# A change to a kernel

A Trainium2 kernel in raw Bass. Each change is traced through the code before it is run; then its result is given, and at the end why.

## The inputs

From the reference program:

~~~python
kernel_name = 'mk_xattn_seq_d4_seqx_r4_88f8f2'
~~~

The reference program's inputs, by name, type and shape:

~~~text
x: float32 [32, 128, 1024]
ctx_4096: float32 [32, 128, 1024]
mask_Bx1x4096_ff1: float32 [32, 1, 1024]
L0_xattn_W_in: float32 [384, 128]
L0_xattn_b_in: float32 [384]
L0_xattn_W_out: float32 [128, 128]
L0_xattn_b_out: float32 [128]
L1_xattn_Wq: float32 [1024, 1024]
L1_xattn_Aq: float32 [1024, 16]
L1_xattn_Bq: float32 [16, 1024]
L1_xattn_Wk: float32 [1024, 256]
L1_xattn_Ak: float32 [1024, 16]
L1_xattn_Bk: float32 [16, 256]
L1_xattn_Wv: float32 [1024, 256]
L1_xattn_Av: float32 [1024, 16]
L1_xattn_Bv: float32 [16, 256]
L1_xattn_Wo: float32 [1024, 1024]
L1_xattn_Ao: float32 [1024, 16]
L1_xattn_Bo: float32 [16, 1024]
L2_xattn_W_in: float32 [384, 128]
L2_xattn_b_in: float32 [384]
L2_xattn_W_out: float32 [128, 128]
L2_xattn_b_out: float32 [128]
L3_xattn_W1: float32 [6, 6]
L3_xattn_g1: float32 [6]
L3_xattn_b1: float32 [6]
L3_xattn_W2: float32 [3, 6]
L3_xattn_g2: float32 [3]
L3_xattn_b2: float32 [3]
L3_xattn_W3: float32 [1, 3]
L3_xattn_g3: float32 [1]
L3_xattn_b3: float32 [1]
~~~

## The kernel

This version passes the check below. Parts that the changes do not touch are left out, as marked.

~~~python
import numpy as np
import concourse.bass as bass
from concourse import mybir
from contextlib import ExitStack
B, C, T = 32, 128, 1024
H0, CHUNK = 8, 64
D0 = C // H0
NH, NKV = 32, 8
HD = T // NH
R = 16
LORA = 32.0 / 16.0
KNN = 30
# ... lines 13 to 15 left out
P = 128
NT = T // P
KC = T // P
ROUNDS = 4
PAIRS = NT * KNN
PIECES, PW = 5, PAIRS // 5
# ... lines 22 to 28 left out
def program(nc, x_in, ctx_in, mask_in, w_in, b_qkv, w_out, wq, wk, wv, wo, at, bq, bk, bv, bo,
            mlp_k, consts, out, NB=B):
    f32, u32, bf16 = mybir.dt.float32, mybir.dt.uint32, mybir.dt.bfloat16
    ALU, ACT, AX = mybir.AluOpType, mybir.ActivationFunctionType, mybir.AxisListType
    TOTAL = NB * PAIRS
# ... lines 34 to 42 stand in the diff
    NCH = COLS // CW
    PCH = PCOLS // CW
    stack = ExitStack()
    with stack:
        def sb(name, shape, dt=f32):
            return stack.enter_context(nc.sbuf_tensor(name, shape, dt))
        def sem(name):
            return stack.enter_context(nc.semaphore(name))
        table_dram = nc.dram_tensor("x3T_scratch", [NB, T, C], f32).ap()
# ... lines 52 to 58 stand in the diff
        Wq = arena[:, o:o + KC * T].rearrange("p (k n) -> p k n", k=KC); o += KC * T
        Wo = arena[:, o:o + KC * T].rearrange("p (k n) -> p k n", k=KC); o += KC * T
        Wk = arena[:, o:o + KC * 256].rearrange("p (k n) -> p k n", k=KC); o += KC * 256
        Wv = arena[:, o:o + KC * 256].rearrange("p (k n) -> p k n", k=KC); o += KC * 256
        tab_flat = arena[:, o:o + NT * C]
        o += NT * C
        xxrow = arena[:, o:o + T]; o += T
        SPARE = o
        o = 3 * B * PAIRS
        ctx = arena[:, o:o + T]
        X0 = arena[:, o + T:o + 2 * T]
        X1 = sb("X1", [P, T])
# ... lines 71 to 73 left out
        reg = sb("reg", [P, 3 * T + V1W + V2W])
        q_sb, kT = reg[:, 0:T], reg[:, T:2 * T]
        hT_flat = reg[:, 2 * T:3 * T]
        hT = hT_flat.rearrange("p (k n) -> p k n", k=KC)
        tab = hT_flat.rearrange("p (t r) -> p t r", t=NT)
        q1 = kT
        V1 = reg[:, 3 * T:3 * T + V1W].rearrange("p (h d) -> p h d", d=HD + 1)
        V2 = reg[:, 3 * T + V1W:3 * T + V1W + V2W].rearrange("p (c e d) -> p c e d", e=2, d=VW)
        kexp = sb("kexp", [P, 2048])
        OT = sb("OT", [P, T])
        ctxT = sb("ctxT", [P, NT, P])
        S01 = sb("S01", [P, 2 * T])
        S = [S01[:, n * T:(n + 1) * T] for n in range(2)]
        ET = sb("ET", [P, T])
# ... lines 88 to 91 left out
        roots_of = two(arena[:, SPARE:SPARE + 2 * PAIRS])
        sq_zy, factor = two(tab_flat[:, 0:2 * PAIRS]), two(tab_flat[:, 2 * PAIRS:4 * PAIRS])
        hyp, offset = sq_zy[:, 0, :], sq_zy[:, 1, :]
        pd01 = sb("pd01", [P, 2 * T])
        pd = [pd01[:, n * T:(n + 1) * T] for n in range(2)]
        gat = sb("gat", [P, 4 * T])
        OHW = OHROWS * 2 * P
        oh = [gat[:, :].bitcast(bf16)[:, n * OHW:(n + 1) * OHW] for n in range(NOH)]
        k1_plain = gat[:, 4 * T - 256:4 * T]
# ... lines 101 to 107 left out
        maskT = sb("maskT", [P, T])
# ... lines 109 to 123 left out
        WL = [sb(f"WL{n}", [P, 4 * P]) for n in range(2)]
        bL = sb("bL", [P, 2, 4])
        bqs = sb("bqs", [P, 2])
        bof = sb("bof", [P, 2])
        con = sb("con", [P, consts.shape[1]])
        ident = con[:, 0:128]
        parity = con[:, 128:130]
        ones96 = con[:, 130:226]
        iota_p = con[:, 226:227]
        blockmask = con[:, 227:231]
        headmask = con[:, 231:235]
        pairmask = con[:, 235:237]
        negone = con[:, 237:238]
        eps = con[:, 238:239]
        neg_part = con[96:102, 239:240]
        iota64 = con[:, 243:307]
# ... lines 140 to 148 left out
        LROWS = [slice(64 * r, 64 * r + R) for r in range(2)]
        loraA = [reg[rows, 0:3072] for rows in LROWS]
        loraO = [kexp[rows, 0:1024] for rows in LROWS]
        loraB = [gat[rows, 0:2560] for rows in LROWS]
        def pb(name, n):
            return stack.enter_context(nc.psum_tensor(name, [P, 512 * n], f32))
        SC = [pb("SCA", 2), pb("SCB", 2)]
        TP = pb("TP", 2)
        PD = pb("PD", 1)
        MISC = pb("MISC", 1)
        w_ld, lora_ps, lora_done, bo_ps, prep_done = (sem(n) for n in (
            "w_ld", "lora_ps", "lora_done", "bo_ps", "prep_done"))
        lora_ld = sem("lora_ld")
        w1_ld = [sem(f"w1_ld{n}") for n in range(4)]
        ctx_ld, x_ld, mask_ld, x3_st, table_st, sph_st = (sem(n) for n in (
            "ctx_ld", "x_ld", "mask_ld", "x3_st", "table_st", "sph_st"))
# ... lines 165 to 174 left out
        kexp_done, exp_done, et_evac, ot_evac, std_done, tab_done, sqrt_done, atan_done = (sem(n) for n in (
            "kexp_done", "exp_done", "et_evac", "ot_evac", "std_done", "tab_done", "sqrt_done", "atan_done"))
# ... lines 177 to 186 left out
        bias_ready, side_ready = sem("bias_ready"), sem("side_ready")
# ... lines 188 to 191 left out
        part_ld = [sem(f"part_ld{q}") for q in range(PARTS)]
        mlp_ld, stat_in, stat_ps, tstd_done, coef_done, h3_st, att_ld, att_lin, att_in, att_exp = (sem(n) for n in (
            "mlp_ld", "stat_in", "stat_ps", "tstd_done", "coef_done", "h3_st", "att_ld", "att_lin", "att_in", "att_exp"))
        l1_ready, l1_seen, h1_lin, h1_done, l2_ready, h2_done, a2_lin, a2_done, l3_ready, l3_seen, h3_done = (
            sem(n) for n in ("l1_ready", "l1_seen", "h1_lin", "h1_done", "l2_ready", "h2_done", "a2_lin", "a2_done",
# ... lines 197 to 203 left out
        chan = lambda rows, n, width: arena[0:rows, bass.ds(n * width, width)]
        hstat = reg[:, 0:2 * 6 * NCH].rearrange("p (j n) -> p j n", j=2)
        MK = kexp[:, 0:mlp_k.shape[1]]
        o = 0
        k1 = MK[0:GR, o:o + 5 * 2 * GR].rearrange("p (a n) -> p a n", a=5); o += 5 * 2 * GR
        k2 = MK[0:GR, o:o + 2 * GR].rearrange("p (h n) -> p h n", h=2); o += 2 * GR
        k3 = MK[0:GR, o:o + G]; o += G
        group_mean = MK[0:GR, o:o + GR]; o += GR
        all_mean = MK[0:G, o:o + P]; o += P
        g1, b1, g2, b2, g3, b3 = (MK[:, o + a:o + b] for a, b in ((0, 2), (2, 4), (4, 5), (5, 6), (6, 7), (7, 8)))
        L1w = ET[0:GR, 0:2 * GR]
        act2 = [S[0], S[1], pd[0]]
# ... lines 216 to 224 stand in the diff
        BD = [free[0:GROWS, n * UC * 64:(n + 1) * UC * 64].rearrange("r (h p j l) -> r h p j l", h=2, p=32, l=LV)
              for n in range(2)]
        WT = [w.rearrange("p (l c j) -> p l c j", l=LV, j=4) for w in (free[:, 8192:12288], reg[:, 0:4096])]
        X3D = [w.rearrange("p (l c) -> p l c", l=LV) for w in (free[:, 12288:14336], kexp[:, :])]
# ... lines 229 to 231 left out
        x3b = [ctx, X0]
# ... lines 233 to 237 left out
        attT = [TP[0:GROWS, n * 512:n * 512 + 256] for n in range(2)]
        FIN = [PD, MISC]
        hmv = small[:, 0:4].rearrange("p (j s) -> p j s", j=2)
        stat, mean, tstd, dev = (small[:, o:o + 2] for o in (4, 6, 8, 10))
# ... lines 242 to 252 left out
        def settle(eng):
            eng.sem_inc(waited, 1)
        WCHUNKS = [(W, kc, w) for W, w in ((Wk, NKV * HD), (Wv, NKV * HD), (Wq, T), (Wo, T)) for kc in range(KC)]
        A_OF = [{id(Wq): a[:, 0:1024], id(Wk): a[:, 1024:2048], id(Wv): a[:, 2048:3072], id(Wo): o}
                for a, o in zip(loraA, loraO)]
        B_OF = [{id(Wq): b[:, 0:1024], id(Wk): b[:, 1024:1280], id(Wv): b[:, 1280:1536], id(Wo): b[:, 1536:2560]}
                for b in loraB]
# ... lines 260 to 265 stand in the diff
                sp.dma_start(loraO[r], at[3, :, :]).then_inc(lora_ld, 16)
                for (lo, hi), d in (((0, 1024), bq), ((1024, 1280), bk), ((1280, 1536), bv), ((1536, 2560), bo)):
# ... lines 268 to 282 stand in the diff
                sp.dma_start(lo_dram, loT[:, :]).then_inc(lo_st, 16)
                sp.dma_start(idx_dram[b, :, :], idT[:, :]).then_inc(id_st, 16)
                sp.wait_ge(lo_st, i * 16 + 16)
                sp.wait_ge(id_st, i * 16 + 16)
# ... lines 287 to 302 left out
            with sp.Fori(0, NB // 2) as pair:
# ... lines 304 to 311 left out
            for q in range(1, PARTS - 1):
# ... lines 313 to 318 left out
            load_part(sp, PARTS - 1)
            for q in range(PARTS):
                sp.wait_ge(l3_seen, (q + 1) * PCH // 2)
                sp.dma_start(h3_dram[q, :, :, :, :].rearrange("f g p w -> (f g) (p w)"),
                             arena[0:G, q * PCOLS:(q + 1) * PCOLS]).then_inc(h3_st, 16)
                sp.wait_ge(h3_st, 16 * (q + 1))
                for f in range(PIECES):
                    sp.dma_start(att_part(q).rearrange("p (b f w) -> p b f w", f=PIECES, w=PW)[:, :, f, :],
# ... lines 327 to 344 left out
            with sp.Fori(0, NB // 2 - 1) as pair:
# ... lines 346 to 356 left out
        def _(pool):
# ... lines 358 to 426 left out
            def tangents(i, part=None):
# ... lines 428 to 433 left out
                if part in (None, 0):
# ... lines 435 to 439 left out
                    G_.tensor_tensor(flag, sph[:, 1, :], sph[:, 2, :], ALU.mult).then_inc(div_in, 1)
# ... lines 441 to 450 left out
            def turn(i):
                pool.wait_ge(atan_done, i + 1)
                settle(pool)
                G_.tensor_tensor(sph[:, 1:3, :], sph[:, 1:3, :], factor, ALU.mult).then_inc(turn_step, 1)
# ... lines 455 to 457 left out
                G_.tensor_tensor(sph[:, 2, :], sph[:, 2, :], offset, ALU.add).then_inc(sph_done, 1)
                pool.wait_ge(sph_done, i + 2)
                settle(pool)
            def consume(i, n):
# ... lines 462 to 476 left out
                G_.tensor_tensor(crd[:, n * OHROWS:(n + 1) * OHROWS, :, :].rearrange("p k a c -> p (k a) c"),
                                 prod[:, :, 0, :], prod[:, :, 1, :], ALU.add).then_inc(crd_done, 1)
# ... lines 479 to 482 left out
            def rounds(i):
# ... lines 484 to 511 left out
                def blend(s, y):
# ... lines 513 to 517 left out
                    G_.tensor_tensor(y[:, :], y[:, :], maskT[:, :], ALU.mult).then_inc(blend_step, 1)
                    pool.wait_ge(blend_step, i * 2 + s + 1)
                    settle(pool)
                    G_.tensor_tensor(X1[:, :], X1[:, :], X0[:, :], ALU.add).then_inc((sum_done, res_done)[s], 1)
# ... lines 522 to 554 left out
            with pool.Fori(0, NB // 2) as pair:
# ... lines 556 to 566 left out
            def split(i, par, k):
# ... lines 568 to 576 left out
                step(G_.tensor_scalar(Lf[par], idl[par], 1.0 / HV, -(0.5 - 0.5 / HV), ALU.mult, ALU.add))
                step(G_.tensor_scalar(Lf[par], Lf[par], ROUNDER, None, ALU.add))
                step(G_.tensor_scalar(Lf[par], Lf[par], -ROUNDER, None, ALU.add))
                step(G_.tensor_scalar(Ltmp, Lf[par], -float(HV), None, ALU.mult))
                G_.tensor_tensor(Hf[par], Ltmp, idl[par], ALU.add).then_inc(lh_done, 1)
            with pool.Fori(0, NB // 2) as pair:
                for odd in range(2):
                    split(pair * 2 + odd, odd, pair)
# ... lines 585 to 605 stand in the diff
                    pe.wait_ge(*behind)
                if part < 2:
                    last = mm(PD[0:96, :], ones96, X0[:, part * 512:(part + 1) * 512], start=True, stop=True)
                else:
                    for t in range(NT):
                        last = mm(PD[:, t:t + 1], X0[:, t * P:(t + 1) * P], negone, start=True, stop=True)
                last.then_inc(xx_ready, 1)
            def distance(b, t, h, behind=None):
                if behind:
                    pe.wait_ge(*behind)
                if t == 0 and h == 0:
                    pe.wait_ge(xx_evac, b * 3 + 3)
                    pe.wait_ge(xx_parts, b + 1)
                    pe.wait_ge(ctx_ld, b * 16 + 16)
                mm(PD[:, :], ctx[:, t * P:(t + 1) * P], ctx[:, h * 512:(h + 1) * 512], start=True, stop=False)
# ... lines 621 to 628 stand in the diff
                for n, w in enumerate((lof, idxf)):
                    flat = w[:, :, :].rearrange("p t k -> p (t k)")
                    for half in range(2):
                        last = nc.tensor.transpose(MISC[0:GROWS, n * 256 + half * P:n * 256 + (half + 1) * P],
                                                   flat[:, half * GROWS:(half + 1) * GROWS], ident)
                last.then_inc(split_ready, 1)
            def fill(i, n, place, ahead=0):
                pe.wait_ge(oh_done, i * GROUPS + n + 1)
                pe.wait_ge(nb_used, i * GROUPS + n + 1 - ahead)
                for kk in range(OHROWS):
                    for half in range(2):
                        o = (2 * kk + half) * 3 * NT
                        for part in range(3):
                            last = mm(place[:, o:o + 3 * NT], oh[n % NOH][:, kk * 256 + half * P:kk * 256 + (half + 1) * P],
# ... lines 643 to 654 left out
            def rounds(i):
                def keys(s):
# ... lines 657 to 660 left out
                    for h in range(2):
                        last = mm(SC[1][:, h * 512:(h + 1) * 512], WL[s][:, 128:256], ctx[:, h * 512:(h + 1) * 512],
                                  start=True, stop=True)
                    last.then_inc(k_ready, 1)
                def queries(s):
# ... lines 666 to 669 left out
                    for h in range(2):
                        last = mm(SC[0][:, h * 512:(h + 1) * 512], WL[s][:, 0:128], ctx[:, h * 512:(h + 1) * 512],
                                  start=True, stop=True)
                    last.then_inc(q_ready, 1)
                def chunk_values(s):
                    pe.wait_ge(*((proj_evac, i * 2 + 1) if s else (oproj_used, i + 1)))
                    own = WL[s][:, 256:384].rearrange("p (q e d) -> p q e d", e=2, d=D0)
                    for n in range(T // CHUNK):
                        for h in range(2):
                            last = mm(TP[64 * h:64 * h + 64, n * 64:(n + 1) * 64],
                                      ctx[:, n * CHUNK:(n + 1) * CHUNK], own[:, :, h, :], start=True, stop=True)
                    last.then_inc(v_ready, 1)
                def turn_context():
                    pe.wait_ge(v2_evac, i * 2 + 1)
                    for t in range(NT):
                        last = nc.tensor.transpose(TP[:, t * P:(t + 1) * P], ctx[:, t * P:(t + 1) * P], ident)
                    last.then_inc(ctxT_ready, 1)
                def turn_hidden():
                    pe.wait_ge(v2_evac, i * 2 + 2)
                    pe.wait_ge(xl_done, i * 2 + 2)
                    for kc in range(KC):
                        last = nc.tensor.transpose(TP[:, kc * P:(kc + 1) * P], X1[:, kc * P:(kc + 1) * P], ident)
                    last.then_inc(hT_ready, 1)
                def full_keys():
                    pe.wait_ge(ctxT_evac, i + 1)
                    pe.wait_ge(et_evac, i * 24 + 12)
                    for c in range(2):
                        for kc in range(KC):
                            last = mm(SC[1][:, c * P:(c + 1) * P], Wk[:, kc, c * P:(c + 1) * P], ctxT[:, kc, :],
                                      start=(kc == 0), stop=(kc == KC - 1))
                    last.then_inc(k_ready, 1)
                def full_values():
                    pe.wait_ge(ctxT_evac, i + 1)
                    pe.wait_ge(et_evac, i * 24 + 12)
                    for kc in range(KC):
                        last = mm(SC[1][:, 512:768], ctxT[:, kc, :], Wv[:, kc, :], start=(kc == 0), stop=(kc == KC - 1))
# ... lines 706 to 714 left out
                def scores(s, g):
                    pe.wait_ge(et_evac, i * 24 + 8 * s + 2 * g + 2)
                    if s == 2:
# ... lines 718 to 720 left out
                        for b in range(2):
                            c = 2 * g + b
                            for half in range(2):
                                rows, o = slice(64 * half, 64 * half + 64), half * 512 + b * 256
# ... lines 725 to 740 left out
                    wide = kexp[:, (g % 2) * T:(g % 2 + 1) * T].rearrange("p (h t) -> p h t", h=4)
                    for j in range(4):
                        for half in range(2):
                            k = j ^ half
                            c, o, rows = 4 * g + k, half * 512 + (j // 2) * 256, slice(64 * half, 64 * half + 64)
# ... lines 746 to 932 left out
            with pe.Fori(0, NB // 2) as pair:
# ... lines 934 to 937 left out
            x3_half(NB, 1, (tab_done, NB * 2 + 1))
            split(NB)
            pe.wait_ge(split_evac, NB + 1)
# ... lines 941 to 953 stand in the diff
                pe.wait_ge(l1_seen, n + 1)
                first_layer(n, n % 2)
            for n in range(PCH - AHEAD, GROUPS):
                fill(NB, n, (MISC, PD)[n % 2], 1)
            def second_layer(n, u):
# ... lines 959 to 968 stand in the diff
                    pe.wait_ge(stat_in, 2 * l + n + 1)
                    if l < 2:
                        w = 2 - l
                        mm(PD[0:GR, 0:w], group_mean, stat[0:GR, 0:w], start=True, stop=True).then_inc(stat_ps, 1)
                    else:
# ... lines 974 to 991 stand in the diff
                for u in range(PCH // 2):
                    n = i * (PCH // 2) + u
                    pe.wait_ge(a2_done, n + 1)
                    pe.wait_ge(h3_done, n + 1)
                    for h in range(2):
                        last = mm(SC[u % 2][0:G, h * CW:(h + 1) * CW], k3, act2[u % 3][0:GR, h * CW:(h + 1) * CW],
# ... lines 998 to 1007 left out
            def chunk(i, c):
# ... lines 1009 to 1014 left out
                for p in range(16):
                    for h in range(2):
                        last = mm(SC[c % 2][64 * h:64 * h + 64, p * 64:(p + 1) * 64], A1[c % 2][:, h, p, :],
# ... lines 1018 to 1020 left out
            def final(i, par, k, half, piece):
# ... lines 1022 to 1027 left out
                for l in range(4 * piece, 4 * piece + 4):
                    for h in range(2):
                        last = mm(FIN[h][:, half * 256:(half + 1) * 256], X3D[par][64 * h:64 * h + 64, l, :],
# ... lines 1031 to 1065 left out
            with pe.Fori(0, (NB - 4) // 4) as four:
                for u in range(4):
                    aggregate(four * 4 + 2 + u, u % 2, four * 2 + 1 + u // 2)
            aggregate(NB - 2, 0, NB // 2 - 1)
            aggregate(NB - 1, 1, NB // 2 - 1, last=True)
# ... lines 1071 to 1080 stand in the diff
                    act.wait_ge(atan_in, b)
                if part < 2:
                    A(xxrow[0:96, part * 512:(part + 1) * 512], PD[0:96, :], ACT.Copy, scale=-0.5).then_inc(xx_evac, 1)
                else:
# ... lines 1085 to 1096 left out
            act.wait_ge(ctx_ld, 16)
            A(X0[:, :], ctx[:, :], ACT.Square).then_inc(sq_done, 1)
# ... lines 1099 to 1106 left out
            def rounds(i):
                def key_evacuate(s):
# ... lines 1109 to 1111 left out
                    A(kT, SC[1][:, :], ACT.Identity, bias=bL[:, s, 1:2]).then_inc(k_evac, 1)
                    act.wait_ge(k_evac, i * 3 + 2 * s + 1)
                def query_evacuate(s):
# ... lines 1115 to 1117 left out
                    A(q_sb, SC[0][:, :], ACT.Identity, bias=bqs[:, s:s + 1], scale=0.25).then_inc(q_evac, 1)
                def value_evacuate(s):
                    act.wait_ge(v_ready, i * 2 + s + 1)
                    for h in range(2):
                        rows = slice(64 * h, 64 * h + 64)
                        last = A(V2[rows, :, h, 0:D0], TP[rows, :].rearrange("p (c d) -> p c d", d=D0), ACT.Copy)
                    last.then_inc(v2_evac, 1)
                def expand(s, g):
                    act.wait_ge(scores_ready, i * 24 + 1 + max(0, 8 * s + 2 * g - 2))
                    for h in range(4):
                        o = (g % 2) * T + h * 256
                        last = A(kexp[:, o:o + 256], kT[:, g * 256:(g + 1) * 256], ACT.Copy, scale=headmask[:, h:h + 1])
                    last.then_inc(kexp_done, 1)
                def context_evacuate():
# ... lines 1132 to 1134 left out
                    A(ctxT[:, :, :].rearrange("p t c -> p (t c)"), TP[:, :], ACT.Copy).then_inc(ctxT_evac, 1)
                def hidden_evacuate():
                    act.wait_ge(table_st, i * 16 + 16)
                    act.wait_ge(hT_ready, i + 1)
                    A(hT_flat, TP[:, :], ACT.Copy).then_inc(hT_evac, 1)
                def full_key_evacuate():
                    act.wait_ge(k_ready, i * 3 + 2)
                    A(k1_plain, SC[1][:, 0:256], ACT.Copy).then_inc(k_evac, 1)
                    act.wait_ge(k_evac, i * 3 + 2)
                def full_value_evacuate():
                    act.wait_ge(v1_ready, i + 1)
                    A(V1[:, :, 0:HD], SC[1][:, 512:768].rearrange("p (h d) -> p h d", d=HD), ACT.Copy).then_inc(v1_evac, 1)
# ... lines 1147 to 1164 left out
                def evict(s, h):
# ... lines 1166 to 1168 left out
                    A(ET[:, o:o + 512], SC[h // 2 % 2][:, o:o + 512], ACT.Copy).then_inc(et_evac, 1)
# ... lines 1170 to 1188 left out
                def project_evacuate(s, y):
                    act.wait_ge(oproj_ready, i * 3 + s + 1)
                    A(y[:, :], TP[:, :], ACT.Identity, bias=bof[:, s:s + 1]).then_inc(proj_evac, 1)
# ... lines 1192 to 1202 left out
                def load_ahead():
                    act.wait_ge(pair_ready, i * 4 + 4)
                    act.dma_start(hT_flat, ctx_in[(i + 1) % NB, :, :]).then_inc(ahead_ld, 16)
                def load_context():
                    act.wait_ge(pd_evac, i * 16 + 16)
                    act.wait_ge(v_ready, i * 2 + 2)
                    act.dma_start(ctx[:, :], ctx_in[(i + 1) % NB, :, :]).then_inc(ctx_ld, 16)
# ... lines 1210 to 1353 left out
            act.sem_inc(h1_lin, 2)
            act.sem_inc(h3_done, 2)
            def norm_root(l, rows):
                act.wait_ge(stat_ps, 2 * l + 2)
                w = 2 if l == 0 else 1
                A(tstd[0:rows, 0:w], PD[0:rows, 0:w], ACT.Sqrt, bias=eps[0:rows, :]).then_inc(tstd_done, 1)
                act.wait_ge(coef_done, l + 2)
            norm_root(0, GR)
            with act.Fori(0, NCH // 2) as i:
                for u in range(2):
                    n = i * 2 + u
                    act.wait_ge(l1_ready, n + NCH + 1)
                    act.wait_ge(l2_ready, n + 1)
                    for h in range(2):
                        last = A(S[u][0:GR, h * CW:(h + 1) * CW], SC[u][0:GR, h * CW:(h + 1) * CW], ACT.Identity,
                                 scale=gain[0:GR, h:h + 1], bias=shift[0:GR, h:h + 1])
                    last.then_inc(h1_lin, 1)
            norm_root(1, GR)
            def second_norm(n, u):
                act.wait_ge(l3_ready, n + 1)
                settle(act)
                A(act2[u % 3][0:GR, :], chan(GR, n, 2 * CW), ACT.Identity,
                  scale=gain[0:GR, 2:3], bias=shift[0:GR, 2:3]).then_inc(a2_lin, 1)
            def logits(n, u):
                act.wait_ge(l3_ready, n + 4)
                settle(act)
                A(chan(G, n, 2 * CW), SC[u % 2][0:G, :], ACT.Copy).then_inc(h3_done, 1)
            def third_part(first, last):
                for u in range(PCH // 2):
                    if not last or u + 2 < PCH // 2:
# ... lines 1384 to 1387 left out
            if PARTS > 1:
                with act.Fori(0, PARTS - 1) as i:
                    third_part(i * (PCH // 2), False)
            third_part((PARTS - 1) * (PCH // 2), True)
            norm_root(2, P)
            act.wait_ge(att_ld, 16 * PIECES * PARTS)
            for q in range(PARTS):
# ... lines 1395 to 1398 left out
            for q in range(PARTS):
                exponentials(q)
            def blocks(i, v, part):
                half, w = v // 2, v % 2
                if part == 0:
                    act.wait_ge(ba_done, i * 2 + half + 5)
                    act.wait_ge(chunk_ready, i * 8 + 2 * v + 2)
                src = BA[half].rearrange("r (h p) l -> r h p l", h=2)[:, :, 32 * w:32 * w + 32, :]
                for j in (2 * part, 2 * part + 1):
                    last = A(BD[v % 2][:, :, :, j, :], src, ACT.Copy, scale=blockmask[0:GROWS, j:j + 1])
                if part:
                    last.then_inc(bd_done, 1)
            def columns(i, c):
# ... lines 1412 to 1415 left out
                A(WT[half][:, :, c % 4 * 16:c % 4 * 16 + 16, :].rearrange("p l c j -> p l (c j)"),
                  SC[c % 2][:, :].rearrange("p (n l) -> p l n", l=LV), ACT.Copy).then_inc(wt_done, 1)
            def aggregate(i, last=False):
                for v in (1, 2):
                    blocks(i, v, 0)
                    blocks(i, v, 1)
                    columns(i, 2 * v - 2)
                    columns(i, 2 * v - 1)
                blocks(i, 3, 0)
                columns(i, 4)
                blocks(i, 3, 1)
                columns(i, 5)
                if not last:
                    blocks(i + 1, 0, 0)
                    blocks(i + 1, 0, 1)
# ... lines 1431 to 1434 left out
            blocks(0, 0, 0)
            blocks(0, 0, 1)
            with act.Fori(0, NB // 4 - 1) as four:
# ... lines 1438 to 1443 left out
        def _(dve):
            V = nc.vector
            dve.sem_inc(nb_used, 1)
            dve.sem_inc(topk_done, 1)
            dve.sem_inc(oproj_used, 1)
            dve.sem_inc(xl_done, 1)
# ... lines 1450 to 1462 stand in the diff
                V.tensor_copy(side[:, 64 * h:64 * h + 64], con[96:102, 240 + h:241 + h].broadcast_to([6, 64]))
            V.tensor_copy(row_sel[:, :], con[0:96, 242:243].broadcast_to([96, P])).then_inc(side_ready, 1)
            V.memset(V2[:, :, :, 0:D0], 0.0)
# ... lines 1466 to 1471 stand in the diff
                settle(dve)
                V.tensor_scalar(oh[n % NOH], oh[n % NOH], iota_p, None, ALU.is_equal).then_inc(oh_done, 1)
            def consume(i, n, place):
                dve.wait_ge(nb_ready, i * GROUPS + n + NOH + 1)
# ... lines 1476 to 1479 left out
                pairs = slice(2 * n * OHROWS, 2 * (n + 1) * OHROWS)
                V.tensor_tensor(prod[:, :, :, :],
                                place[:, 0:6 * OHROWS * NT].rearrange("p (k h c) -> p k h c", c=3, h=NT),
                                hm[:, pairs, :].unsqueeze(3).broadcast_to([P, 2 * OHROWS, NT, 3]),
                                ALU.mult).then_inc(nb_used, 1)
# ... lines 1485 to 1491 left out
            def rounds(i):
# ... lines 1493 to 1497 left out
                def search(t, lo, hi):
                    buf, found = pd[t % 2], search_step[t % 2]
                    for n in range(lo, hi):
# ... lines 1501 to 1520 left out
                def mask_bias():
                    dve.wait_ge(mask_ld, i * 48 + 48)
                    V.tensor_scalar(mbias[:, :], mraw, 0.0, neg_part, ALU.is_le, ALU.mult).then_inc(bias_ready, 1)
                def front(s, g):
                    keys = P if s == 2 else CHUNK
                    rows = T // keys
                    dve.wait_ge(scores_ready, i * 24 + 8 * s + 2 * g + 3)
                    V.reduce_max(mx[g % 2][:, 0:rows], SC[g % 2][:, :].rearrange("p (r k) -> p r k", k=keys), AX.X,
                                 negate=True).then_inc(front_done, 1)
                def normalise(n):
# ... lines 1531 to 1533 left out
                    rows = T // (CHUNK if n < 8 else P)
                    width = 256 // rows
                    got = TP[:, n % 2 * 512:n % 2 * 512 + rows * (width + 1)].rearrange("p (r d) -> p r d", d=width + 1)
                    step(V.reciprocal(sm[n % 2][:, 0:rows], got[:, :, width]))
                    V.tensor_tensor(on[n % 2][:, :].rearrange("p (r d) -> p r d", d=width), got[:, :, 0:width],
                                    sm[n % 2][:, 0:rows].unsqueeze(2).broadcast_to([P, rows, width]), ALU.mult)\
                        .then_inc(norm_done, 1)
                def full_residual():
# ... lines 1542 to 1544 left out
                    step(V.tensor_tensor(X0[:, :], SC[0][:, :], X1[:, :], ALU.add))
# ... lines 1546 to 1554 left out
                def scaled(n):
                    dve.wait_ge(std_done, i * 2 + n + 1)
                    step(V.reciprocal(rstd[:, :], std[:, :]))
                    V.scalar_tensor_tensor(drop[:, :], mv[:, 0:1], -1.0, rstd[:, :], ALU.mult, ALU.mult).then_inc(scale_done, 1)
# ... lines 1559 to 1652 left out
            dve.sem_inc(l1_seen, 2)
# ... lines 1654 to 1660 left out
            def stats(n, u):
# ... lines 1662 to 1665 left out
                last.then_inc(l1_seen, 1)
# ... lines 1667 to 1706 left out
            dve.wait_ge(l1_seen, NCH + 2)
            batch_norm(0, GR, GR, g1, b1)
            def leaky(buf, n, lin, done):
                s = buf[0:GR, :]
                dve.wait_ge(lin, n)
                V.scalar_tensor_tensor(s, s, 0.2, s, ALU.mult, ALU.max).then_inc(done, 1)
            def second_stats(n, u):
# ... lines 1714 to 1716 left out
                V.tensor_copy(chan(GR, n, CW), TP[0:GR, u * CW:(u + 1) * CW]).then_inc(h2_done, 1)
# ... lines 1718 to 1725 left out
            dve.wait_ge(h2_done, NCH + 2)
# ... lines 1727 to 1744 left out
            dve.wait_ge(l3_seen, NCH // 2)
            batch_norm(2, G, P, g3, b3)
            rows = GB * NT
            parts = [(att_part(q).rearrange("p (r k) -> p r k", k=KNN), att_mx[:, q * rows:(q + 1) * rows])
                     for q in range(PARTS)]
            def shifted(q):
# ... lines 1751 to 1754 left out
                V.tensor_tensor(a, a, m.unsqueeze(2).broadcast_to([P, rows, KNN]), ALU.subtract).then_inc(att_in, 1)
# ... lines 1756 to 1762 left out
            def normalise(i, par):
                dve.wait_ge(attT_ready, i + 1)
                settle(dve)
                V.tensor_tensor(attn[par], att[:, bass.ds(i * PAIRS, PAIRS)].rearrange("p (t k) -> p t k", k=KNN),
                                att_mx[:, bass.ds(i * NT, NT)].unsqueeze(2).broadcast_to([P, NT, KNN]),
                                ALU.mult).then_inc(attn_done, 1)
            def weights(i, par, half):
# ... lines 1770 to 1774 left out
                cols = slice(half * P, (half + 1) * P)
                for l in range(LV):
                    last = V.scalar_tensor_tensor(BA[half][:, :, l], Lf[par][:, cols], float(l), attT[par][:, cols],
                                                  ALU.is_equal, ALU.mult)
# ... lines 1779 to 1788 left out
            def finish(i, par, k):
# ... lines 1790 to 1793 left out
                place = lambda w, h: w.rearrange("p (t h c) -> p t h c", h=2, c=64)[:, :, h, :]
                for h in range(2):
                    got = FIN[h][:, :].rearrange("p (a c j) -> p a j c", a=2, j=4)
                    sides = [place(w, h).rearrange("p (a j) c -> p a j c", a=2) for w in (ob[par], x3b[par])]
                    last = V.tensor_tensor(sides[0], got, sides[1], ALU.add)
# ... lines 1799 to 1824 left out
            with dve.Fori(0, (NB - 4) // 4) as four:
# ... lines 1826 to 1829 left out
def constants():
    p = np.arange(P)
    c = np.zeros((P, 307), np.float32)
    c[:, 0:128] = np.eye(P)
    c[:, 128:130] = p[:, None] // 64 == np.arange(2)[None, :]
    c[:, 130:226] = 1.0
    c[:, 226] = p
    c[:, 227:231] = p[:, None] // KNN == np.arange(4)[None, :]
    c[:, 231:235] = p[:, None] // D0 % 4 == np.arange(4)[None, :]
    c[:, 235:237] = p[:, None] // HD % 2 == np.arange(2)[None, :]
    c[:, 237] = -1.0
    c[:, 238] = EPS
    c[:, 243:307] = np.arange(64)[None, :]
    rest = np.float32(NEG)
    for n in range(3):
        part = (rest.view(np.uint32) & np.uint32(0xFFFF0000)).view(np.float32)
        c[96 + n, 239] = c[99 + n, 239] = part
        rest = np.float32(rest - part)
        c[96 + n, 240] = c[99 + n, 241] = 1.0
        c[32 * n, 242] = 1.0
    assert rest == 0
    return c
# ... lines 1852 to 1880 stand in the diff
    parts += [np.full((P, 1), g(n)[0], np.float32) for n in ("g3", "b3")]
    return np.concatenate([np.pad(a, ((0, P - a.shape[0]), (0, 0))) for a in parts], axis=1)
def layout(d):
    g = lambda n: np.asarray(d[n])
    t = lambda a: np.ascontiguousarray(a)
    heads = np.arange(T).reshape(2, 4, NH // NKV, HD).transpose(0, 2, 1, 3).reshape(-1)
    bias = np.stack([np.concatenate([g(f"L{l}_xattn_b_in").reshape(3, C), g(f"L{l}_xattn_b_out").reshape(1, C)])
                     for l in (0, 2)])
    return {
        "x": t(g("x")), "ctx": t(g("ctx_4096")), "mask": t(g("mask_Bx1x4096_ff1")),
        "w_in": t(np.stack([g(f"L{l}_xattn_W_in").T for l in (0, 2)])),
        "b_qkv": t(bias.transpose(2, 0, 1)),
        "w_out": t(np.stack([g(f"L{l}_xattn_W_out").T for l in (0, 2)])),
        "wq": t(g("L1_xattn_Wq")[:, heads]), "wk": t(g("L1_xattn_Wk")), "wv": t(g("L1_xattn_Wv")), "wo": t(g("L1_xattn_Wo")[heads]),
        "at": t(np.stack([g(f"L1_xattn_A{n}").T for n in "qkv"] + [g("L1_xattn_Ao")[heads].T])),
        "bq": t(g("L1_xattn_Bq")[:, heads]), "bk": t(g("L1_xattn_Bk")), "bv": t(g("L1_xattn_Bv")), "bo": t(g("L1_xattn_Bo")),
        "mlp_k": mlp_layout(d),
        "consts": constants(),
    }
def kernel(**inputs):
# ... lines 1901 to 1904 left out
    aps = [nc.dram_tensor(f"in_{n}", a.shape, mybir.dt.from_np(a.dtype), kind="ExternalInput").ap()
           for n, a in arrays.items()]
    out = nc.dram_tensor("out", (B, C, T), mybir.dt.float32, kind="ExternalOutput").ap()
# ... lines 1908 to 1910 left out
~~~

## The check

Each version is built for the chip and then run in the instruction-level simulator with its race detector on. The run must end, and the outputs must be finite and agree with the reference within bounds. A version can fail by a data race, a semaphore race, a deadlock, NaN or inf, wrong values, a read of memory that it has not written, or a refusal by the build. The simulator fills memory that was never written with NaN and refuses most reads of bytes that still belong to an earlier tile.

## Change 1, to the kernel above

~~~diff
--- before.py
+++ after.py
@@ -34,9 +34,7 @@
     GB = min(8, NB)
     PARTS = NB // GB
     G = PIECES * GB
-    GR = P
-    HALF = G // 2
-    HR = 3 * HALF
+    GR = 3 * G
     PCOLS = P * PW
     COLS = PARTS * PCOLS
     CW = 512
@@ -52,7 +50,7 @@
         idx_dram = nc.dram_tensor("index_scratch", [NB, GROWS, 2 * P], f32).ap()
         lo_dram = nc.dram_tensor("low_scratch", [GROWS, 2 * P], bf16).ap()
         x3_dram = nc.dram_tensor("x3_scratch", [NB, P, T], f32).ap()
-        sph_dram = nc.dram_tensor("sph_scratch", [PARTS, 2, 3, PIECES, GB // 2, P, PW], f32).ap()
+        sph_dram = nc.dram_tensor("sph_scratch", [PARTS, 3, PIECES, GB, P, PW], f32).ap()
         h3_dram = nc.dram_tensor("logit_scratch", [PARTS, PIECES, GB, P, PW], f32).ap()
         arena = sb("arena", [P, 3 * B * PAIRS + 2 * T])
         o = 0
@@ -216,9 +214,8 @@
         att = arena[:, 0:TOTAL]
         att_part = lambda q: att[:, q * GB * PAIRS:(q + 1) * GB * PAIRS]
         def load_part(eng, q):
-            for a in range(2):
-                eng.dma_start(arena[64 * a:64 * a + HR, q * PCOLS:(q + 1) * PCOLS],
-                              sph_dram[q, a, :, :, :, :, :].rearrange("c f g p w -> (c f g) (p w)")).then_inc(part_ld[q], 16)
+            eng.dma_start(arena[0:GR, q * PCOLS:(q + 1) * PCOLS],
+                          sph_dram[q, :, :, :, :, :].rearrange("c f g p w -> (c f g) (p w)")).then_inc(part_ld[q], 16)
         LV, HV = 16, 64
         UC = 64
         free = arena[:, B * PAIRS:]
@@ -260,6 +257,12 @@
         N_WLD = 16 * 6
         @BLK.sync
         def _(sp):
+            for n in range(2):
+                sp.dma_start(WL[n][:, 0:384], w_in[n, :, :]).then_inc(w_ld, 16)
+            sp.dma_start(WL[0][:, 384:512], w_out[0, :, :]).then_inc(w_ld, 16)
+            sp.dma_start(WL[1][:, 384:512], w_out[1, :, :]).then_inc(w_ld, 16)
+            sp.dma_start(bL[:, :, :], b_qkv).then_inc(w_ld, 16)
+            sp.dma_start(con[:, :], consts).then_inc(w_ld, 16)
             for r in range(2):
                 sp.dma_start(loraA[r].rearrange("r (n k) -> r n k", n=3), at[0:3, :, :].rearrange("n r k -> r n k"))\
                     .then_inc(lora_ld, 16)
@@ -268,15 +271,9 @@
                     sp.dma_start(loraB[r][:, lo:hi], d).then_inc(lora_ld, 16)
             for n, (W, d) in enumerate(((Wk, wk), (Wv, wv), (Wq, wq), (Wo, wo))):
                 sp.dma_start(W, d.rearrange("(k p) n -> p k n", p=P)).then_inc(w1_ld[n], 16)
-            for n in range(2):
-                sp.dma_start(WL[n][:, 0:384], w_in[n, :, :]).then_inc(w_ld, 16)
-            sp.dma_start(WL[0][:, 384:512], w_out[0, :, :]).then_inc(w_ld, 16)
-            sp.dma_start(WL[1][:, 384:512], w_out[1, :, :]).then_inc(w_ld, 16)
-            sp.dma_start(bL[:, :, :], b_qkv).then_inc(w_ld, 16)
-            sp.dma_start(con[:, :], consts).then_inc(w_ld, 16)
             def store_spherical(i, b):
                 sp.wait_ge(sph_done, i + 2)
-                sp.dma_start(sph_dram[b // GB, b % GB // (GB // 2), :, :, b % (GB // 2), :, :].rearrange("c f p w -> p (c f) w"),
+                sp.dma_start(sph_dram[b // GB, :, :, b % GB, :, :].rearrange("c f p w -> p (c f) w"),
                              sph[:, :, :].rearrange("p c (f w) -> p (c f) w", w=PW)).then_inc(sph_st, 16)
             def spread(i, b, spherical_of):
                 sp.wait_ge(split_evac, i + 1)
@@ -585,21 +582,10 @@
         @BLK.tensor
         def _(pe):
             mm = nc.tensor.matmul
-            pe.wait_ge(lora_ld, 16 * 12)
-            for n, (W, kc, w) in enumerate(WCHUNKS):
-                if n >= 2:
-                    pe.wait_ge(lora_done, n - 1)
-                for c in range(0, w, 512):
-                    r = c // 512 if w > 512 else n % 2
-                    last = mm(SC[n % 2][:, c:min(c + 512, w)], A_OF[r][id(W)][:, kc * P:(kc + 1) * P],
-                              B_OF[r][id(W)][:, c:min(c + 512, w)], start=True, stop=True)
-                last.then_inc(lora_ps, 1)
             pe.wait_ge(w_ld, N_WLD)
             for n in range(2):
                 last = mm(MISC[:, n:n + 1], WL[n][:, 384:512], bL[:, n, 2:3], start=True, stop=True)
             last.then_inc(bo_ps, 1)
-            pe.wait_ge(prep_done, 1)
-            pe.wait_ge(side_ready, 1)
             def norms(b, part, behind=None):
                 pe.wait_ge(sq_done, b + 1)
                 if behind:
@@ -621,8 +607,20 @@
                 mm(PD[:, :], row_sel, xxs[:, h * 512:(h + 1) * 512], start=False, stop=True).then_inc(pd_ready, 1)
             for part in range(3):
                 norms(0, part, (xx_evac, part) if part else None)
+            pe.wait_ge(lora_ld, 16 * 12)
+            for n, (W, kc, w) in enumerate(WCHUNKS):
+                if n >= 2:
+                    pe.wait_ge(lora_done, n - 1)
+                for c in range(0, w, 512):
+                    r = c // 512 if w > 512 else n % 2
+                    last = mm(SC[n % 2][:, c:min(c + 512, w)], A_OF[r][id(W)][:, kc * P:(kc + 1) * P],
+                              B_OF[r][id(W)][:, c:min(c + 512, w)], start=True, stop=True)
+                last.then_inc(lora_ps, 1)
+            pe.wait_ge(prep_done, 1)
+            pe.wait_ge(side_ready, 1)
             for h in range(2):
                 distance(0, 0, h, (pd_evac, 1) if h else None)
+            pe.wait_ge(lora_done, len(WCHUNKS))
             def split(i):
                 pe.wait_ge(gather_ready, i + 1)
                 pe.wait_ge(nb_used, i * GROUPS + 1)
@@ -941,13 +939,11 @@
             pe.wait_ge(tab_done, NB * 2 + 2)
             def first_layer(n, u):
                 for h in range(2):
-                    for a in range(2):
-                        rows, o = slice(64 * a, 64 * a + HR), 64 * a
-                        last = mm(SC[u][o:o + 64, h * CW:(h + 1) * CW], L1w[rows, h * GR + 64 * a:h * GR + 64 * a + 64],
-                                  arena[rows, n * CW:(n + 1) * CW], start=True, stop=True)
+                    last = mm(SC[u][0:GR, h * CW:(h + 1) * CW], L1w[:, h * GR:(h + 1) * GR], chan(GR, n, CW),
+                              start=True, stop=True)
                 last.then_inc(l1_ready, 1)
             pe.wait_ge(coef_done, 1)
-            pe.wait_ge(part_ld[0], 32)
+            pe.wait_ge(part_ld[0], 16)
             for n in range(PCH):
                 if n >= AHEAD:
                     fill(NB, n - AHEAD, (MISC, PD)[(n - AHEAD) % 2], 1)
@@ -959,10 +955,8 @@
                 pe.wait_ge(h1_done, n + 1)
                 pe.wait_ge(h2_done, n + 1)
                 for h in range(2):
-                    for a in range(2):
-                        rows = slice(64 * a, 64 * a + HR)
-                        last = mm(TP[64 * a:64 * a + 64, u * CW:(u + 1) * CW], k2[rows, h, 64 * a:64 * a + 64],
-                                  S[u][rows, h * CW:(h + 1) * CW], start=(h == 0), stop=(h == 1))
+                    last = mm(TP[0:GR, u * CW:(u + 1) * CW], k2[:, h, :], S[u][0:GR, h * CW:(h + 1) * CW],
+                              start=(h == 0), stop=(h == 1))
                 last.then_inc(l2_ready, 1)
             def norm_sums(l):
                 for n in range(2):
@@ -974,18 +968,26 @@
                         mm(PD[:, 0:1], all_mean, stat[0:G, 0:1], start=True, stop=True).then_inc(stat_ps, 1)
             pe.sem_inc(l2_ready, 2)
             pe.sem_inc(l3_ready, 3)
+            def first_pass(lo, hi):
+                with pe.Fori(lo, hi) as i:
+                    for u in range(2):
+                        pe.wait_ge(l1_seen, i * 2 + u + 1)
+                        first_layer(i * 2 + u, u)
             for q in range(1, PARTS):
-                pe.wait_ge(part_ld[q], 32)
-                for n in range(q * PCH, (q + 1) * PCH):
-                    pe.wait_ge(l1_seen, n + 1)
-                    first_layer(n, n % 2)
+                pe.wait_ge(part_ld[q], 16)
+                first_pass(q * PCH // 2, (q + 1) * PCH // 2)
             norm_sums(0)
             pe.wait_ge(coef_done, 2)
             first_layer(0, 0)
-            for n in range(NCH - 1):
-                pe.wait_ge(h1_lin, n + 2)
-                first_layer(n + 1, (n + 1) % 2)
-                second_layer(n, n % 2)
+            with pe.Fori(0, NCH // 2 - 1) as i:
+                for u in range(2):
+                    n = i * 2 + u
+                    pe.wait_ge(h1_lin, n + 2)
+                    first_layer(n + 1, 1 - u)
+                    second_layer(n, u)
+            pe.wait_ge(h1_lin, NCH)
+            first_layer(NCH - 1, 1)
+            second_layer(NCH - 2, 0)
             second_layer(NCH - 1, 1)
             norm_sums(1)
             with pe.Fori(0, PARTS) as i:
@@ -1071,10 +1073,10 @@
         @BLK.scalar
         def _(act):
             A = nc.scalar.activation
+            act.dma_start(ctx[:, :], ctx_in[0, :, :]).then_inc(ctx_ld, 16)
             act.wait_ge(w_ld, N_WLD)
             for n in range(2):
                 A(bqs[:, n:n + 1], bL[:, n, 0:1], ACT.Copy, scale=0.25)
-            act.dma_start(ctx[:, :], ctx_in[0, :, :]).then_inc(ctx_ld, 16)
             def norms(b, part, reused=True):
                 act.wait_ge(xx_ready, b * 3 + part + 1)
                 if part == 0 and reused:
@@ -1450,13 +1452,6 @@
             dve.sem_inc(bias_ready, 1)
             dve.sem_inc(res_done, 1)
             V.memset(V1[:, :, HD:HD + 1], 1.0)
-            for n, (W, kc, w) in enumerate(WCHUNKS):
-                if kc == 0:
-                    dve.wait_ge(w1_ld[n // KC], 16)
-                dve.wait_ge(lora_ps, n + 1)
-                V.scalar_tensor_tensor(W[:, kc, :], SC[n % 2][:, 0:w], LORA, W[:, kc, :],
-                                       ALU.mult, ALU.add).then_inc(lora_done, 1)
-            dve.wait_ge(lora_done, len(WCHUNKS))
             dve.wait_ge(w_ld, N_WLD)
             dve.wait_ge(bo_ps, 1)
             for h in range(2):
@@ -1466,6 +1461,13 @@
             for e in range(2):
                 V.tensor_copy(V2[:, :, e, D0], parity[:, e:e + 1].broadcast_to([P, 64]))
             V.tensor_tensor(bof[:, :], MISC[:, 0:2], bL[:, :, 3], ALU.add).then_inc(prep_done, 1)
+            for n, (W, kc, w) in enumerate(WCHUNKS):
+                if kc == 0:
+                    dve.wait_ge(w1_ld[n // KC], 16)
+                dve.wait_ge(lora_ps, n + 1)
+                V.scalar_tensor_tensor(W[:, kc, :], SC[n % 2][:, 0:w], LORA, W[:, kc, :],
+                                       ALU.mult, ALU.add).then_inc(lora_done, 1)
+            dve.wait_ge(lora_done, len(WCHUNKS))
             dve.wait_ge(prep_done, 1)
             def onehot(i, n):
                 dve.wait_ge(oh_ld[n % NOH], i * (16 * GROUPS // NOH) + 16 * (n // NOH) + 16)
@@ -1852,29 +1854,17 @@
 def mlp_layout(d):
     g = lambda n: np.asarray(d[f"L3_xattn_{n}"])
     groups = PIECES * min(8, np.asarray(d["x"]).shape[0])
-    half = groups // 2
-    n = np.arange(groups)
-    place = lambda c: n % 8 // 4 * 64 + c * half + n // 8 * 4 + n % 4
-    def blocks(w, wide=True):
-        outs = w.shape[1]
-        k = np.zeros((P, (outs + 2) // 3 * P if wide else groups), w.dtype)
-        for c in range(3):
-            for o in range(outs):
-                k[place(c), o // 3 * P + place(o % 3) if wide else n] = w[c, o]
-        return k
-    def rep(v):
-        r = np.zeros((P, 1), v.dtype)
-        for c in range(3):
-            r[place(c), 0] = v[c]
-        return r
+    def blocks(w):
+        k = np.zeros((w.shape[0], groups, w.shape[1], groups), w.dtype)
+        for n in range(groups):
+            k[:, n, :, n] = w
+        return k.reshape(w.shape[0] * groups, -1)
     w1, w2, w3 = g("W1"), g("W2"), g("W3")
+    rep = lambda v: np.repeat(v, groups)[:, None]
     parts = [blocks(w1[:, 0:3].T), blocks(w1[:, 3:6].T)]
     parts += [blocks(np.stack([w1[:, 3 + c]] * 3)) for c in range(3)]
-    parts += [blocks(w2[:, 0:3].T), blocks(w2[:, 3:6].T), blocks(w3.T, wide=False)]
-    mean = np.zeros((P, P), np.float32)
-    for c in range(3):
-        mean[np.ix_(place(c), place(c))] = np.float32(1.0) / np.float32(groups)
-    parts += [mean]
+    parts += [blocks(w2[:, 0:3].T), blocks(w2[:, 3:6].T), blocks(w3.T)]
+    parts += [np.repeat(np.repeat(np.eye(3, dtype=np.float32), groups, 0), groups, 1) / np.float32(groups)]
     full = np.zeros((P, P), np.float32)
     full[0:groups, :] = 1.0 / groups
     parts += [full] + [rep(v) for n in ("g1", "b1") for v in (g(n)[0:3], g(n)[3:6])] + [rep(g("g2")), rep(g("b2"))]
~~~

### Trace

1. The hunks in order, without judgement.
 - GR: P becomes 3*G; HALF and HR go.
 - `sph_dram` loses its half axis.
 - `load_part`: two DMAs on `part_ld[q]` become one.
 - sp: the `w_ld` loads move ahead of the LoRA loads; `store_spherical` gets a new index.
 - PE start: LoRA products (SC) move behind `norms(0, ...)` (PD); the `prep_done` and `side_ready` waits move; a `lora_done` wait is added.
 - PE MLP: `first_layer`, `second_layer` become single matmuls (SC, TP); `part_ld` waits become 16; two static loops become Fori loops.
 - act: the ctx load moves before the `w_ld` wait.
 - dve: the LoRA adds move behind `bof`/`prep_done`.
 - host: `mlp_layout` is rebuilt.

2. Sizes. With NB = 32, GB = 8, PARTS = 4, G = 40, so GR = 120. PAIRS = 240, PW = 48, PCOLS = 6144, PCH = 12, NCH = 48. Constants: k1 takes 5*240 = 1200 columns, k2 240, k3 40, group_mean 120, all_mean 128, and the eight vectors 8: 1736, inside kexp's 2048.
 The host makes the same widths: the L1 blocks are 3 inputs by 6 outputs, 120 x 240, five times; the w2 blocks 120 x 120 twice; w3 120 x 40; the mean 120 x 120; full 128 x 128. Padding gives P rows. Offsets agree.

3. Do the rows mean the same on both sides? `load_part` flattens "(c f g)", so row = c*40 + f*8 + g. `blocks` sets `k[:, n, :, n]`, row c*40 + n, column o*40 + n. Output o = 0..5 falls in half h = o//3 at h*120 + (o%3)*40 + n, exactly `L1w[:, h * GR:(h + 1) * GR]`. k3's output row n = f*8 + g matches the `(f g)` store of `h3_dram`. The mean averages 40 rows of one channel, and `rep` repeats each channel's value 40 times. Consistent.

4. The scratch. Store: `sph_dram[b // GB, :, :, b % GB, :, :]` leaves c, f, p, w; the c stride is PIECES times the f stride, so "(c f)" merges. For b = 0 it is part 0, g = 0; b = 17: part 2, g = 1; b = 31: part 3, g = 7. Every (part, g) belongs to exactly one b. The load reads 120 x 6144 contiguous floats. One DMA gives 16, and PE's waits are 16. Waits by other engines on `part_ld`, if any, are left out; none is printed.

5. Are the matmul operands legal? `first_layer`: stationary `L1w[:, ...]` is [120, 120], moving `chan(GR, n, CW)` is [120, 512], output `SC[u][0:GR, h*512:...]` one bank from partition 0. The Trainium skill's PSUM page allows at most 512 fp32 per matmul output. `second_layer`: k2[:, h, :] on 120 rows against `S[u][0:GR, ...]`, h = 0 starts and h = 1 stops in the same TP bank for u. No second accumulation group opens there between the two. Rows 120 to 127 are no longer named by the printed statistics, since they all use GR. Legal.

6. The Fori loops. `first_pass` for q = 1 runs i = 6..11, n = 12..23; q = 3 runs i = 18..23, n = 36..47. The wait `l1_seen >= i*2+u+1` is n + 1 as before; dve seeds 2, so chunk n-2, the previous user of SC[u], has been read.
 The main loop has 23 trips: i = 0, n = 0: `h1_lin >= 2`, first_layer(1, 1), second_layer(0, 0). n = 1: wait 3, first_layer(2, 0), second_layer(1, 1). i = 11, u = 0, n = 22: wait 24, first_layer(23, 1). i = 22, u = 1: n = 45, wait 47, first_layer(46, 0), second_layer(45, 1). The tail waits 48, issues first_layer(47, 1), second_layer(46, 0), second_layer(47, 1). Each chunk occurs once, and with the seed of 2 the count n + 2 says chunk n-1, last in that SC, has been evacuated. No bound is off.

7. Start-up: can the new order deadlock? PE waits `w_ld`, 6 loads = 96 = N_WLD, issues the MISC products (`bo_ps`), then `norms(0, 0)` waiting `sq_done >= 1`. act raises that after ctx_ld 16, issued first on its queue. act evacuates PD after `xx_ready`; parts 1 and 2 on PE wait for `xx_evac` 1 and 2. dve needs only `w_ld` and `bo_ps` for `bof`, then reaches the LoRA adds. PE then issues chunks 0 and 1; at n = 2 it waits `lora_done >= 1`, which dve gives after `w1_ld[0]` and `lora_ps >= 1`. No cycle appears in the printed lines; act's lines around its first norms are left out.

8. Who reads PD and MISC early? norms touch PD, LoRA only SC, `bof` only MISC. `ones96` and `negone` are in con, covered by PE's `w_ld` wait. `distance(0, 0, 0)` writes PD after `xx_evac >= 3` and `xx_parts >= 1`; `row_sel` is covered by the moved `side_ready` wait. PE meets MISC again in `split`, after `prep_done`, hence after dve's read.

9. The removed order: `prep_done` used to follow all LoRA adds. Who now runs ahead of them? PE reads Wq to Wo and reuses SC and TP in later code; `pe.wait_ge(lora_done, len(WCHUNKS))`, 32, stands before all of it. act's printed writes to kT, q_sb, k1_plain over loraA and loraB follow `k_ready`/`q_ready`, raised by PE after that wait. expand writes kexp (loraO) after reading kT, so later too. xxrow lies at columns 21504 to 22528 of arena, past the weights (20480) and tab_flat, so the early evacuation does not overlap the weights being loaded; ctx and X0 start at 23040. dve's own wait for 32 remains, so its search follows. The placement of xxs is left out and cannot be judged.

10. Moving the sp loads only changes issue order; each has its own semaphore count at its full total. act's ctx load needs nothing earlier: nothing printed writes ctx before.

11. Weighing. Layout, counts and loop bounds agree. The riskiest new access is PE work running before the LoRA adds finish, reusing SC and weights; `pe.wait_ge(lora_done, len(WCHUNKS))` closes it. The remaining doubt is in left-out lines (xxs, other `part_ld` waits). The forecast is a pass.

Verdict before the run: it passes the check (chance of passing: 86 in 100).

### Result

The version passed the check.

## Why change 1 passed

A near version failed with a data race:

~~~text
PsumBankConflict: PSUM bank conflict (core 0): PE WRITE(SCB) and the earlier DVE READ(SCB) both use PSUM bank 2, partitions 0-31, and nothing orders them: the earlier instruction is DVE instruction #40 and engine PE is only synchronized with DVE instructions through #38.
[cut]
~~~

From that version to this one:

~~~diff
--- before.py
+++ after.py
@@ -621,4 +621,5 @@
             for h in range(2):
                 distance(0, 0, h, (pd_evac, 1) if h else None)
+            pe.wait_ge(lora_done, len(WCHUNKS))
             def split(i):
                 pe.wait_ge(gather_ready, i + 1)
~~~

The easiest place to break is the end of the LoRA products on PE. The loop's own wait, `pe.wait_ge(lora_done, n - 1)`, asks for 30 at n = 31. That covers DVE's adds for chunks 0 to 29, but not chunk 30 in SCA or chunk 31 in SCB.

Before the change, `prep_done` was raised after DVE's `dve.wait_ge(lora_done, len(WCHUNKS))`, so PE's `pe.wait_ge(prep_done, 1)` covered all 32 adds. The change raises `prep_done` before those adds, so it no longer covers them. The added `pe.wait_ge(lora_done, len(WCHUNKS))` asks for 32 before later code reuses SC.

The near version lacks exactly that line. Its message names a PE write to SCB against DVE instruction #40, with PE synchronized only through #38. Likely #40 is the add of chunk 31 and #38 that of chunk 29, two apart as the loop's wait predicts; the message does not name the code lines. The PE write is likely the first `keys` product into `SC[1]`.

The deciding rule is the message's: accesses by two engines to one PSUM bank and partitions must be ordered. The Trainium skill's PSUM page agrees, and says the hardware does not arbitrate.

The trace in hindsight. Step 9 decided it, naming the displaced `prep_done` order and the wait for 32; it did not work out that the loop alone reaches only 30.

Step 9 is false in "k1_plain over loraA and loraB": `k1_plain` is gat columns 3840 to 4095, while `loraB` ends at 2560. Of the three, only kT and q_sb overlap loraA.

Step 5 is false in "they all use GR": `batch_norm(2, G, P, g3, b3)` and `norm_root(2, P)` name 128 rows, which the product with `all_mean` writes.

Steps 4, 7 and 9 left doubts on unprinted lines: other `part_ld` waits, act's first norms, xxs. The pass settles these for the simulator; no run on a chip is shown.

To carry over. When a change moves a signal ahead of work it used to follow, check which consumers relied on it for that work's completion. In a two-buffer PSUM loop whose wait trails by two, check that a final wait covers the last two reads before the banks are reused.
